# A change to a kernel

A Trainium2 kernel in raw Bass. Each change is traced through the code before it is run; then its result is given, and at the end why.

## The reference

~~~python
import numpy as np
import jax
import jax.numpy as jnp
def _softmax(x, axis=-1):
    return jax.nn.softmax(x, axis=axis)
def _gelu(x):
    return jax.nn.gelu(x, approximate=True)
def _silu(x):
    return jax.nn.silu(x)
def _sigmoid(x):
    return jax.nn.sigmoid(x)
def _layernorm(x, axis=-1, eps=1e-05):
    m = jnp.mean(x, axis=axis, keepdims=True)
    v = jnp.var(x, axis=axis, keepdims=True)
    return (x - m) / jnp.sqrt(v + eps)
def _scatter_add(tgt, idx, src, axis=0):
    return tgt.at[idx].add(src)
def _segment_sum(src, seg, n):
    return jax.ops.segment_sum(src, seg, n)
kernel_name = 'mk_xattn_seq_d2_seqx_r4_de951d'
def setup_inputs(seed: int=0):
    np.random.seed(seed)
    _w = jnp.asarray
    def _rec_inputs():
        import jax
        import jax.numpy as jnp
        _rk = jax.random.key(seed)
        x = -0.000125 + 0.9999 * jax.random.normal(jax.random.fold_in(_rk, 1), (4, 512, 1024), jnp.float32)
        _lenS = 512 - jax.random.randint(jax.random.fold_in(_rk, 7), (4,), 0, max(1, 512 // 4) + 1, jnp.int32)
        _lenS2 = 64 - jax.random.randint(jax.random.fold_in(_rk, 8), (4,), 0, max(1, 64 // 4) + 1, jnp.int32)
        _ctx_4096P = jax.random.normal(jax.random.fold_in(_rk, 11), (4, 16, 1024), jnp.float32)
        _ctx_4096c = jax.random.dirichlet(jax.random.fold_in(_rk, 511), 0.3 * jnp.ones((16,), jnp.float32), (4, 64))
        _ctx_4096t = jnp.einsum('bsk,bkd->bsd', _ctx_4096c, _ctx_4096P)
        _ctx_4096t = _ctx_4096t * jax.lax.rsqrt(jnp.mean(jnp.square(_ctx_4096t)) + 1e-12) * 0.953939
        ctx_4096 = 3.56107e-06 + 0.0156241 * (_ctx_4096t + 0.3 * jax.random.normal(jax.random.fold_in(_rk, 611), (4, 64, 1024), jnp.float32))
        _validS = jnp.arange(512)[None, :] < _lenS[:, None]
        _validS2 = jnp.arange(64)[None, :] < _lenS2[:, None]
        _causal = jnp.tril(jnp.ones((512, 512), dtype=bool))
        mask_BxS2_ik0 = jnp.where(jnp.broadcast_to(_validS2[:, :], (4, 64)), 0, 1).astype(jnp.int32)
        return (x, ctx_4096, mask_BxS2_ik0)
    x, ctx_4096, mask_BxS2_ik0 = _rec_inputs()
    def _L0_xattn_setup():
        import jax, jax.numpy as jnp
        import numpy as np
        R = 64
        SCALING = 32.0 / R
        key = jax.random.key(seed)
        k1, k2, k3, k4 = jax.random.split(key, 4)
        B, S, H, NA, NB = (4, 512, 1024, 4, 8)
        x = jax.random.normal(k1, (B, S, H), dtype=jnp.float32)
        lora_A = jax.random.normal(k2, (NA, R, H), dtype=jnp.float32) * (1.0 / np.sqrt(H))
        lora_B = jax.random.normal(k3, (NB, H, R), dtype=jnp.float32) * (1.0 / np.sqrt(R))
        router_W = jax.random.normal(k4, (NB, H), dtype=jnp.float32) * (1.0 / np.sqrt(H))
        router_b = jnp.zeros((NB,), dtype=jnp.float32)
        return {'x': x, 'lora_A': lora_A, 'lora_B': lora_B, 'router_W': router_W, 'router_b': router_b}
    _L0_xattn_all = _L0_xattn_setup()
    _L0_xattn_in = {k: v for k, v in _L0_xattn_all.items() if k in ('lora_B', 'router_W', 'router_b')}
    del _L0_xattn_all
    def _L1_xattn_setup():
        import jax, jax.numpy as jnp
        import numpy as np
        H = 1024
        NH = 32
        HD = H // NH
        key = jax.random.key(seed)
        ks = jax.random.split(key, 12)
        B, L, V = (2, 256, 256)
        s = 1.0 / np.sqrt(H)
        return {'hidden_states': jax.random.normal(ks[0], (B, L, H), jnp.float32), 'vision_features': jax.random.normal(ks[1], (B, V, H), jnp.float32), 'attention_mask': jax.random.randint(ks[2], (B, V), 0, 2, jnp.int32), 'Wq': jax.random.normal(ks[3], (H, H), jnp.float32) * s, 'bq': jnp.zeros((H,), jnp.float32), 'Wk': jax.random.normal(ks[4], (H, H), jnp.float32) * s, 'bk': jnp.zeros((H,), jnp.float32), 'Wv': jax.random.normal(ks[5], (H, H), jnp.float32) * s, 'bv': jnp.zeros((H,), jnp.float32), 'Wo': jax.random.normal(ks[6], (H, H), jnp.float32) * s, 'bo': jnp.zeros((H,), jnp.float32), 'ln_g': jnp.ones((H,), jnp.float32), 'ln_b': jnp.zeros((H,), jnp.float32)}
    _L1_xattn_all = _L1_xattn_setup()
    _L1_xattn_in = {k: v for k, v in _L1_xattn_all.items() if k in ('Wq', 'bq', 'Wk', 'bk', 'Wv', 'bv', 'Wo', 'bo', 'ln_g', 'ln_b')}
    del _L1_xattn_all
    return {'x': x, 'ctx_4096': ctx_4096, 'mask_BxS2_ik0': mask_BxS2_ik0, 'L0_xattn_lora_B': _L0_xattn_in['lora_B'], 'L0_xattn_router_W': _L0_xattn_in['router_W'], 'L0_xattn_router_b': _L0_xattn_in['router_b'], 'L1_xattn_Wq': _L1_xattn_in['Wq'], 'L1_xattn_bq': _L1_xattn_in['bq'], 'L1_xattn_Wk': _L1_xattn_in['Wk'], 'L1_xattn_bk': _L1_xattn_in['bk'], 'L1_xattn_Wv': _L1_xattn_in['Wv'], 'L1_xattn_bv': _L1_xattn_in['bv'], 'L1_xattn_Wo': _L1_xattn_in['Wo'], 'L1_xattn_bo': _L1_xattn_in['bo'], 'L1_xattn_ln_g': _L1_xattn_in['ln_g'], 'L1_xattn_ln_b': _L1_xattn_in['ln_b']}
def reference(x, ctx_4096, mask_BxS2_ik0, L0_xattn_lora_B, L0_xattn_router_W, L0_xattn_router_b, L1_xattn_Wq, L1_xattn_bq, L1_xattn_Wk, L1_xattn_bk, L1_xattn_Wv, L1_xattn_bv, L1_xattn_Wo, L1_xattn_bo, L1_xattn_ln_g, L1_xattn_ln_b):
    import jax
    import jax.numpy as jnp
    def _L0_xattn_ref(x, lora_A, lora_B, router_W, router_b):
        import jax, jax.numpy as jnp
        import numpy as np
        R = 64
        SCALING = 32.0 / R
        logits = jnp.einsum('bsh,nh->bsn', x, router_W) + router_b
        w = jax.nn.softmax(logits, axis=-1)
        a_sum = jnp.einsum('bsh,arh->bsr', x, lora_A)
        y = jnp.einsum('bsr,nhr->bsnh', a_sum, lora_B)
        upd = jnp.einsum('bsn,bsnh->bsh', w, y)
        out = x + SCALING * upd
        return jnp.nan_to_num(out, nan=0.0, posinf=10000.0, neginf=-10000.0)
    def _L1_xattn_ref(hidden_states, vision_features, attention_mask, Wq, bq, Wk, bk, Wv, bv, Wo, bo, ln_g, ln_b):
        import jax, jax.numpy as jnp
        import numpy as np
        H = 1024
        NH = 32
        HD = H // NH
        B, L, _ = hidden_states.shape
        Vn = vision_features.shape[1]
        Q = (hidden_states @ Wq.T + bq).reshape(B, L, NH, HD)
        K = (vision_features @ Wk.T + bk).reshape(B, Vn, NH, HD)
        Vv = (vision_features @ Wv.T + bv).reshape(B, Vn, NH, HD)
        scores = jnp.einsum('blhd,bvhd->bhlv', Q, K) / np.sqrt(HD).astype(np.float32)
        mask = (attention_mask != 0)[:, None, None, :]
        scores = jnp.where(mask, scores, -jnp.inf)
        attn = jax.nn.softmax(scores, axis=-1)
        ctx = jnp.einsum('bhlv,bvhd->blhd', attn, Vv).reshape(B, L, H)
        attn_out = ctx @ Wo.T + bo
        x = hidden_states + attn_out
        mu = jnp.mean(x, axis=-1, keepdims=True)
        var = jnp.mean(jnp.square(x - mu), axis=-1, keepdims=True)
        return (x - mu) / jnp.sqrt(var + 1e-05) * ln_g + ln_b
    x = _L0_xattn_ref(x, ctx_4096, L0_xattn_lora_B, L0_xattn_router_W, L0_xattn_router_b)
    x = _L1_xattn_ref(x, ctx_4096, mask_BxS2_ik0, L1_xattn_Wq, L1_xattn_bq, L1_xattn_Wk, L1_xattn_bk, L1_xattn_Wv, L1_xattn_bv, L1_xattn_Wo, L1_xattn_bo, L1_xattn_ln_g, L1_xattn_ln_b)
    return x
_drawn_inputs = setup_inputs
def setup_inputs(seed=0):
    import zlib
    import numpy as np
    out = dict(_drawn_inputs(seed))
    spreads = {'L0_xattn_router_b': (0.0, 0.567),
     'L1_xattn_bq': (0.0, 0.8),
     'L1_xattn_bk': (0.0, 0.8),
     'L1_xattn_bv': (0.0, 0.1),
     'L1_xattn_bo': (0.0, 0.1),
     'L1_xattn_ln_g': (1.0, 0.2),
     'L1_xattn_ln_b': (0.0, 0.1)}
    factors = {'L1_xattn_Wq': 8.0, 'L1_xattn_Wk': 8.0, 'L1_xattn_Wv': 6.226}
    for name, (base, spread) in spreads.items():
        noise = np.random.default_rng([zlib.crc32(name.encode()), seed]).standard_normal(out[name].shape)
        drawn = base * np.exp(spread * noise) if base else spread * noise
        out[name] = jnp.asarray(drawn.astype(out[name].dtype))
    for name, factor in factors.items():
        out[name] = (out[name] * factor).astype(out[name].dtype)
    return out
~~~

## The kernel

This version passes the check below. Parts that the changes do not touch are left out, as marked.

~~~python
from contextlib import ExitStack
import concourse.bass as bass
from concourse import mybir
F32 = mybir.dt.float32
F32R = mybir.dt.float32r
I32 = mybir.dt.int32
U8 = mybir.dt.uint8
ALU = mybir.AluOpType
ACT = mybir.ActivationFunctionType
AX_X = mybir.AxisListType.X
P = 128
NB = 4
TOK = 512
H = 1024
KC = H // P
U = 256
UB = TOK // U
TU = U // P
CB = UB * KC
NH = 32
HD = H // NH
HPC = P // HD
V = 64
R = 64
NR = 8
RC = NR * R // P
LOG = R + NR
SCALE = float(HD) ** -0.5
LORA_SCALE = 32.0 / R
FAR = 3.0e38
EPS = 1e-5
def live(i, n, per):
    return n < per and (not isinstance(i, int) or i * per + n >= 0)
def wait(eng, sem, value):
    if not isinstance(value, int) or value > 0:
        eng.wait_ge(sem, value)
def xattn_kernel(nc, xT, ctxT, mask, BT, rWT, rb, WqT, bq, WkT, bk, WvT, bv, WoT, bo, ln_g, ln_b, out):
# ... lines 38 to 41 left out
    hn_d = nc.dram_tensor("h_rows", (NB, UB, U, H), F32, kind="Internal").ap()
    q_d = nc.dram_tensor("q_cols", (NB, UB, KC // 2, P, 2 * U), F32, kind="Internal").ap()
# ... lines 44 to 46 left out
    with ExitStack() as ctx:
        def sb(name, shape, dt=F32, stack=ctx):
            return stack.enter_context(nc.sbuf_tensor(name, shape, dt))
        def sem(name):
            return ctx.enter_context(nc.semaphore(name))
        ident = sb("ident", [P, P])
        bq_c = sb("bq_c", [P, KC])
        bk_c = sb("bk_c", [P, KC])
        bv_c = sb("bv_c", [P, KC])
        eps_c = sb("eps_c", [P, 1])
        mask_i = sb("mask_i", [P, NB * V], I32)
        mask_f = sb("mask_f", [P, NB, V])
        n_set = sb("n_set", [P, NB])
# ... lines 60 to 73 left out
        kbd_hi = sb("kbd_hi", [P, KC, HPC * V], F32R)
        kbd_lo = sb("kbd_lo", [P, KC, HPC * V], F32R)
        vbd_hi = sb("vbd_hi", [P, KC, 2, P], F32R)
        vbd_lo = sb("vbd_lo", [P, KC, 2, P], F32R)
# ... lines 78 to 93 left out
        k_b = sb("k_b", [P, KC, V], F32, region3)
        v_b = sb("v_b", [P, KC, 2, HD], F32, region3)
# ... lines 96 to 98 left out
        h_t = [sb(f"h_t{k}", [P, U], F32, region4) for k in range(4)]
# ... lines 100 to 114 left out
        g_b = sb("g_b", [P, H])
        lb_b = sb("lb_b", [P, H])
# ... lines 117 to 119 left out
        z_sb = [sb(f"z_sb{k}", [P, H]) for k in range(2)]
# ... lines 121 to 123 left out
        mask_b = sb("mask_b", [P, V])
        stats = sb("stats", [P, 2, 6])
        mv = sb("mv", [P, 2])
        sdev = sb("sdev", [P, 1])
        rstd = sb("rstd", [P, 1])
        ps = ctx.enter_context(nc.psum_tensor("ps", [P, 8, 512], F32))
        ps_al = ps[:, 0, 0:TU * LOG].rearrange("p (t n) -> p t n", t=TU)
        ps_u = [ps[:, 1, :], ps[:, 2, :]]
        ps_up = [ps[:, 3, 0:U], ps[:, 4, 0:U]]
        ps_hn = ps[:, 5, 0:U]
        ps_q = [ps[:, 6, 0:U], ps[:, 7, 0:U]]
        ps_kv = [ps[:, 6, :], ps[:, 7, :]]
        ps_s = [ps[:, 0, :], ps[:, 1, :]]
# ... lines 137 to 139 left out
        ident_set, ident_ready = sem("ident_set"), sem("ident_ready")
# ... lines 141 to 147 left out
        al_mm, route, route_exp = sem("al_mm"), sem("route"), sem("route_exp")
# ... lines 149 to 152 left out
        hn_mm, hn_copied = sem("hn_mm"), sem("hn_copied")
# ... lines 154 to 157 left out
        khi_done, klo_done, vhi_done, vlo_done = sem("khi_done"), sem("klo_done"), sem("vhi_done"), sem("vlo_done")
# ... lines 159 to 161 left out
        s_mm, s_scaled, max_done, sub_done = sem("s_mm"), sem("s_scaled"), sem("max_done"), sem("sub_done")
        exp_done, sum_done, inv_done, p_ready = sem("exp_done"), sem("sum_done"), sem("inv_done"), sem("p_ready")
        pt_mm, phi_done, plo_done = sem("pt_mm"), sem("phi_done"), sem("plo_done")
        pv_mm, chi_done, clo_done = sem("pv_mm"), sem("chi_done"), sem("clo_done")
        o_mm, z_ready, bn_done, ag_done = sem("o_mm"), sem("z_ready"), sem("bn_done"), sem("ag_done")
        sd_done, rstd_done, norm_done = sem("sd_done"), sem("rstd_done"), sem("norm_done")
        gain_done, out_ready = sem("gain_done"), sem("out_ready")
        res_in = [sem(f"res_in{k}") for k in range(2)]
        out_stored = [sem(f"out_stored{k}") for k in range(2)]
        ALL = NB * CB
        def phase_a_over(eng):
            for k in range(2):
                eng.wait_ge(q_stored[k], 16 * ALL // 4)
                eng.wait_ge(hn_stored[k], 16 * ALL // 4)
        UNIT_A = ["route", "q0", "q1", "q2", "expand", "u0", "u1", "q3", "u2", "q4", "u3", "u4", "q5", "u5",
                  "q6", "u6", "u7", "q7", "flush"]
        def run_unit_a(i, p, stages):
            for what in UNIT_A:
                if what[0] == "q":
# ... lines 181 to 187 left out
        def run_phase_a(eng, stages):
            for p in range(UB):
                run_unit_a(0, p, stages)
            with eng.Fori(1, NB) as i:
                for p in range(UB):
                    run_unit_a(i, p, stages)
            run_unit_a(NB - 1, UB, stages)
        def run_phase_b(eng, step):
            for i in range(2):
                for m in range(CB):
                    step(i, m)
            with eng.Fori(2, NB) as i:
                for m in range(CB):
                    step(i, m)
            for m in range(CB, 2 * CB):
                step(NB - 1, m)
        def output_group(m):
            p, c = m // KC, m % KC
            return (4 * (p - 1) + (c - 4) // 2, c % 2) if c >= 4 else (4 * (p - 2) + 2 + c // 2, c % 2)
        block = ctx.enter_context(nc.Block())
        @block.sync
        def _(sp):
# ... lines 210 to 263 left out
            sp.dma_start(g_b[:], ln_g.unsqueeze(0).to_broadcast([P, H])).then_inc(gain_in, 16)
            sp.dma_start(lb_b[:], ln_b.unsqueeze(0).to_broadcast([P, H])).then_inc(gain_in, 16)
            sp.wait_ge(v_mm, 4)
            sp.wait_ge(k_out, KC)
            def load_k(i):
                wait(sp, klo_done, 4 * i)
                sp.dma_start(k_b[:], k_all[:, i, :, :]).then_inc(kv_in, 16)
            def load_v(i):
                sp.wait_ge(v_out, 16)
                wait(sp, vlo_done, 4 * i)
                sp.dma_start(v_b[:].rearrange("p c s d -> p (c s) d"), v_all[:, i, :, :]).then_inc(kv_in, 16)
            def load_q(i, m):
                p, g = m // KC, (m % KC) // 2
                wait(sp, qlo_done, i * CB + m - 2)
                sp.dma_start(q_raw[g % 2][:].rearrange("p a n -> p (a n)"), q_d[i, p, g]).then_inc(q_in[g % 2], 16)
            def load_res(i, n):
                wait(sp, z_ready, 8 * i + 2 * n - 2)
                sp.dma_start(res[n % 2][:], hn_tiles[4 * i + n]).then_inc(res_in[n % 2], 16)
            def store_out(i, n):
                wait(sp, out_ready, 4 * i + n + 1)
                sp.dma_start(out_v[4 * i + n], z_sb[n % 2][:]).then_inc(out_stored[n % 2], 16)
            sp.wait_ge(stage_lo, RC + 2 * KC)
            def step(i, m):
                p, c = m // KC, m % KC
                if m == 0:
                    load_k(i)
                    load_v(i)
                if c % 2 == 0 and live(i, m, CB):
                    load_q(i, m)
                for at, load, n in ((2, True, 2 * (p - 1)), (6, True, 2 * (p - 1) + 1),
                                    (5, False, 2 * (p - 2)), (7, False, 2 * (p - 2) + 1)):
                    if c == at and live(i, n, 4):
                        (load_res if load else store_out)(i, n)
            run_phase_b(sp, step)
            for k in range(2):
                sp.wait_ge(out_stored[k], 16 * NB * 2)
        @block.tensor
        def _(pe):
            def three(dst, pairs, first=True, last=True):
                n = len(pairs)
                for j, (lh, ll, rh, rl) in enumerate(pairs):
                    pe.matmul(dst, lh, rh, start=(first and j == 0), stop=False)
                    pe.matmul(dst, lh, rl, start=False, stop=False)
                    mm = pe.matmul(dst, ll, rh, start=False, stop=(last and j == n - 1))
                return mm
# ... lines 309 to 316 left out
            def u_transposed(i, p):
                for t in range(TU):
                    n = TU * p + t
                    wait(pe, u_ready, TU * UB * i + n + 1)
                    wait(pe, ulo_done, TU * UB * i + n - 1)
                    for j in range(RC):
                        mm = pe.transpose(ps_u[t][:, j * P:(j + 1) * P],
                                          u_sb[t][:].rearrange("p n r -> p (n r)")[:, j * P:(j + 1) * P], ident[:])
                    mm.then_inc(ut_mm, 1)
            def h_rows(i, m):
                wait(pe, h_ready, i * CB + m + 1)
                wait(pe, hn_copied, i * CB + m)
                for t in range(TU):
                    mm = pe.transpose(ps_hn[:, t * P:(t + 1) * P], h_t[m % 4][:, t * P:(t + 1) * P], ident[:])
                mm.then_inc(hn_mm, 1)
            def update(i, m):
                c = m % KC
                wait(pe, ulo_done, TU * UB * i + TU * (m // KC + 1))
                wait(pe, t_ready, i * CB + m - 1)
                cols = slice(c * P, (c + 1) * P)
                three(ps_up[c % 2], [(b_hi[:, j, cols], b_lo[:, j, cols], u_hi[:, j, :], u_lo[:, j, :])
                                     for j in range(RC)]).then_inc(up_mm, 1)
                if c >= 2:
                    h_rows(i, m - 2)
            def last_h_rows(i, p):
                h_rows(i, KC * p + 6)
                h_rows(i, KC * p + 7)
# ... lines 344 to 361 left out
                    pe.wait_ge(stage_lo, RC + KC)
                query(i, m)
            run_phase_a(pe, {"route": route_once, "expand": expand, "update": update, "query": query_in_turn,
                             "flush": last_h_rows})
            pe.wait_ge(ctx_again, 16)
            pe.wait_ge(wk_in, 16)
            for c in range(KC):
# ... lines 369 to 387 left out
            def scores(i, m):
                c = m % KC
                wait(pe, qlo_done, i * CB + m + 1)
                wait(pe, klo_done, 4 * (i + m // CB + 1))
                wait(pe, s_scaled, i * CB + m - 1)
                for t in range(TU):
                    rows = slice(t * P, (t + 1) * P)
# ... lines 395 to 397 left out
            def p_transposed(i, m):
# ... lines 399 to 401 left out
                for g in range(2):
                    for t in range(TU):
                        mm = pe.transpose(ps_t[c % 2][:, g, t * P:(t + 1) * P],
                                          s_sb[c % 4][:, HPC * t + 2 * g:HPC * t + 2 * g + 2, :].rearrange("p h v -> p (h v)"),
                                          ident[:])
                mm.then_inc(pt_mm, 1)
            def context(i, m):
                c = m % KC
                wait(pe, plo_done, i * CB + m + 1)
                wait(pe, vlo_done, 4 * (i + m // CB + 1))
                wait(pe, clo_done, i * CB + m - 1)
                three(ps_v[c % 2], [(vbd_hi[:, c, g, :], vbd_lo[:, c, g, :], p_hi[c % 2][:, g, :], p_lo[c % 2][:, g, :])
                                    for g in range(2)]).then_inc(pv_mm, 1)
            def projection(i, n, part):
                u, t, half = (n // 4) % UB, (n % 4) // 2, n % 2
                if part == 0:
                    wait(pe, clo_done, i * CB + KC * (n // 4 + 1))
                    wait(pe, z_ready, 8 * i + n - 1)
                rows, cols = slice(t * P, (t + 1) * P), slice(half * 512, (half + 1) * 512)
                mm = three(ps_o[n % 2], [(act_hi[u][:, k, rows], act_lo[u][:, k, rows], w_hi[:, k, cols], w_lo[:, k, cols])
# ... lines 422 to 438 left out
        def _(dve):
# ... lines 440 to 511 left out
            def copy_h_rows(i, m):
                c = m % KC
                wait(dve, hn_mm, i * CB + m + 1)
                wait(dve, hn_stored[c // 2 % 2], i * 64 + 32 * (m // KC) + 16 * (c // 4))
                dve.tensor_tensor(hn_sb[c // 2 % 2][:, :, P * (c % 2):P * (c % 2) + P],
                                  ps_hn.rearrange("p (t n) -> p t n", t=TU),
                                  bo_b[:, c * P:(c + 1) * P].unsqueeze(1).to_broadcast([P, TU, P]), ALU.add).then_inc(hn_copied, 1)
            def update(i, m):
                c = m % KC
                add_x(i, m)
                if c >= 2:
                    h_low(i, m - 2)
                if c >= 1:
                    keep_finite(i, m - 1)
                if c >= 3:
                    copy_h_rows(i, m - 3)
                if isinstance(i, int) and i == 0 and m < KC:
                    split_low(RC + m)
            def flush(i, p):
                m = KC * p + KC - 1
                h_low(i, m - 1)
                keep_finite(i, m)
                copy_h_rows(i, m - 2)
                h_low(i, m)
                copy_h_rows(i, m - 1)
                copy_h_rows(i, m)
            run_phase_a(dve, {"route": router, "expand": u_low, "update": update, "query": lambda i, m: None,
                              "flush": flush})
            for n in range(KC):
                split_low(RC + KC + n)
            phase_a_over(dve)
# ... lines 543 to 547 left out
                    for s in range(2):
                        dve.tensor_copy(v_all[64 * s:64 * s + 64, b, half * 8:half * 8 + 8, :],
                                        src[:, :, s, :]).then_inc(v_out, 1)
            def k_low(i):
                wait(dve, khi_done, 4 * i + 4)
                for j in range(HPC):
                    rows, cols = slice(HD * j, HD * j + HD), slice(V * j, V * j + V)
                    dve.tensor_tensor(kbd_lo[rows, :, cols], k_b[rows, :, :], kbd_hi[rows, :, cols],
                                      ALU.subtract).then_inc(klo_done, 1)
            def v_low(i):
                wait(dve, vhi_done, 4 * i + 4)
                for s in range(2):
                    for g in range(2):
                        rows, cols = slice(64 * s, 64 * s + 64), slice(64 * g + HD * s, 64 * g + HD * s + HD)
                        dve.tensor_tensor(vbd_lo[rows, :, g, cols], v_b[rows, :, g, :], vbd_hi[rows, :, g, cols],
                                          ALU.subtract).then_inc(vlo_done, 1)
            def set_mask(i):
                wait(dve, s_scaled, i * CB)
                dve.tensor_copy(mask_b[:], mask_f[:, i, :]).then_inc(mask_set, 1)
# ... lines 567 to 577 left out
            def sum_and_inverse(i, m):
                c = m % KC
                wait(dve, exp_done, i * CB + m + 1)
                wait(dve, inv_done, i * CB + m)
                dve.tensor_reduce(s_sum[:], s_sb[c % 4][:], AX_X, ALU.add).then_inc(sum_done, 1)
                wait(dve, sum_done, i * CB + m + 1)
                wait(dve, p_ready, i * CB + m - 1)
                dve.reciprocal(s_inv[c % 2][:], s_sum[:]).then_inc(inv_done, 1)
            def p_low(i, m):
                wait(dve, phi_done, i * CB + m + 1)
                dve.tensor_tensor(p_lo[m % 2][:], ps_t[m % 2], p_hi[m % 2][:], ALU.subtract).then_inc(plo_done, 1)
            def ctx_low(i, m):
                c, u = m % KC, (m // KC) % UB
                wait(dve, chi_done, i * CB + m + 1)
                dve.scalar_tensor_tensor(act_lo[u][:, c, :], ps_v[c % 2], bv_c[:, c:c + 1], act_hi[u][:, c, :],
                                         ALU.add, ALU.subtract).then_inc(clo_done, 1)
# ... lines 594 to 605 left out
            def moments(i, n):
                dve.wait_ge(mask_step, 6)
                wait(dve, bn_done, 8 * i + 2 * n + 2)
                dve.bn_aggr(mv[:], stats[:].rearrange("p a b -> p (a b)")).then_inc(ag_done, 1)
            def normalise(i, n):
                z = z_sb[n % 2]
                wait(dve, sd_done, 4 * i + n + 1)
                dve.reciprocal(rstd[:], sdev[:]).then_inc(rstd_done, 1)
                wait(dve, rstd_done, 4 * i + n + 1)
                dve.tensor_scalar(z[:], z[:], mv[:, 0:1], rstd[:, 0:1], ALU.subtract, ALU.mult).then_inc(norm_done, 1)
            def step(i, m):
                p, c = m // KC, m % KC
                if live(i, m - 1, CB):
                    scale_and_max(i, m - 1)
                if m == 0:
                    set_mask(i)
                    k_low(i)
                if live(i, m - 2, CB):
                    sum_and_inverse(i, m - 2)
                if live(i, m - 3, CB):
                    p_low(i, m - 3)
                if live(i, m - 4, CB):
                    ctx_low(i, m - 4)
                if m == 3:
                    v_low(i)
                for at, n in ((6, 4 * (p - 1)), (0, 4 * (p - 2) + 1), (2, 4 * (p - 2) + 2), (4, 4 * (p - 2) + 3)):
                    if c == at and live(i, n, 8):
                        residual(i, n)
                for at, stage_, n in ((0, moments, 2 * (p - 2)), (1, normalise, 2 * (p - 2)),
                                      (4, moments, 2 * (p - 2) + 1), (5, normalise, 2 * (p - 2) + 1)):
                    if c == at and live(i, n, 4):
                        stage_(i, n)
            run_phase_b(dve, step)
        @block.scalar
        def _(act):
# ... lines 641 to 665 left out
            def update(i, m):
                if m % KC >= 1:
                    h_high(i, m - 1)
                if isinstance(i, int) and i == 0 and m < KC:
                    split_high(RC + m)
            def flush(i, p):
                h_high(i, KC * p + KC - 1)
            act.wait_ge(small_in, 112)
            run_phase_a(act, {"route": router_exp, "expand": u_high, "update": update, "query": copy_q, "flush": flush})
            act.wait_ge(q_mm, ALL)
            phase_a_over(act)
            for c in range(KC):
                split_high(RC + KC + c)
                act.wait_ge(k_mm, c + 1)
                act.activation(k_all[:, :, c, :], ps_kv[c % 2][:, 0:NB * V].rearrange("p (b v) -> p b v", b=NB),
                               ACT.Identity, bias=bk_c[:, c:c + 1]).then_inc(k_out, 1)
            act.wait_ge(zeroed, 4)
            def k_high(i):
                wait(act, kv_in, 32 * i + 32)
                wait(act, s_mm, i * CB)
                for j in range(HPC):
                    rows, cols = slice(HD * j, HD * j + HD), slice(V * j, V * j + V)
                    act.activation(kbd_hi[rows, :, cols], k_b[rows, :, :], ACT.Copy).then_inc(khi_done, 1)
            def v_high(i):
                wait(act, pv_mm, i * CB)
                for s in range(2):
                    for g in range(2):
                        rows, cols = slice(64 * s, 64 * s + 64), slice(64 * g + HD * s, 64 * g + HD * s + HD)
                        act.activation(vbd_hi[rows, :, g, cols], v_b[rows, :, g, :], ACT.Copy).then_inc(vhi_done, 1)
            def q_high(i, m):
                g = m % KC // 2
                wait(act, q_in[g % 2], i * 64 + 16 * (m // 4 + 1))
                wait(act, s_mm, i * CB + m - 1)
                act.activation(q_hi[m % 2][:], q_raw[g % 2][:, m % 2, :], ACT.Copy).then_inc(qhi_done, 1)
            def exponential(i, m):
                wait(act, sub_done, i * CB + m + 1)
                act.activation(s_sb[m % 4][:], s_sb[m % 4][:], ACT.Exp).then_inc(exp_done, 1)
# ... lines 703 to 706 left out
            def ctx_high(i, m):
                c, u = m % KC, (m // KC) % UB
                wait(act, pv_mm, i * CB + m + 1)
                if c == 0:
                    wait(act, o_mm, 8 * i + 4 * (m // KC - 1))
                act.activation(act_hi[u][:, c, :], ps_v[c % 2], ACT.Identity, bias=bv_c[:, c:c + 1]).then_inc(chi_done, 1)
            def deviation(i, n):
                wait(act, ag_done, 4 * i + n + 1)
                wait(act, rstd_done, 4 * i + n)
                act.activation(sdev[:], mv[:, 1:2], ACT.Sqrt, bias=eps_c[:, 0:1]).then_inc(sd_done, 1)
            def step(i, m):
                p, c = m // KC, m % KC
                if live(i, m, CB):
                    q_high(i, m)
                if m == 0:
                    k_high(i)
                if live(i, m - 3, CB):
                    p_high(i, m - 3)
                if live(i, m - 1, CB):
                    exponential(i, m - 1)
                if live(i, m - 4, CB):
                    ctx_high(i, m - 4)
                if m == 3:
                    v_high(i)
                for at, n in ((0, 2 * (p - 2)), (4, 2 * (p - 2) + 1)):
                    if c == at and live(i, n, 4):
                        deviation(i, n)
            run_phase_b(act, step)
        @block.gpsimd
        def _(pool):
            pool.memset(ident[:], 0.0).then_inc(ident_set, 1)
            pool.memset(eps_c[:], EPS).then_inc(ident_set, 1)
            pool.wait_ge(ident_set, 2)
            pool.affine_select(out=ident[:], in_=ident[:], compare_op=ALU.not_equal, fill=1.0, base=0,
                               pattern=[[-1, P]], channel_multiplier=1).then_inc(ident_ready, 1)
            def expand(i, p):
                for t in range(TU):
                    wait(pool, route, 7 * (UB * i + p) + 7)
# ... lines 745 to 747 left out
            def signs(i, m):
                wait(pool, sign_step, 2 * (i * CB + m) + 2)
                wait(pool, hn_mm, i * CB + m - 3)
                wait(pool, hlo_done, i * CB + m - 3)
                pool.tensor_tensor(h_t[m % 4][:], pos[m % 2][:], neg[m % 2][:], ALU.add).then_inc(sign_ready, 1)
            run_phase_a(pool, {"route": lambda i, p: None, "expand": expand, "update": signs,
                               "query": lambda i, m: None, "flush": lambda i, p: None})
            pool.wait_ge(k_mm, KC)
            for z in (kbd_hi, kbd_lo, vbd_hi, vbd_lo):
                pool.memset(z[:].bitcast(F32), 0.0).then_inc(zeroed, 1)
            pool.wait_ge(gain_in, 32)
            def q_low(i, m):
# ... lines 760 to 766 left out
            def normalise_p(i, m):
                wait(pool, inv_done, i * CB + m + 1)
                pool.tensor_tensor(s_sb[m % 4][:], s_sb[m % 4][:],
                                   s_inv[m % 2][:].unsqueeze(2).to_broadcast([P, TU * HPC, V]), ALU.mult).then_inc(p_ready, 1)
            def gain(i, n):
                z = z_sb[n % 2]
                wait(pool, norm_done, 4 * i + n + 1)
                pool.tensor_tensor(z[:], z[:], g_b[:], ALU.mult).then_inc(gain_done, 1)
            def shift(i, n):
                z = z_sb[n % 2]
                wait(pool, gain_done, 4 * i + n + 1)
                pool.tensor_tensor(z[:], z[:], lb_b[:], ALU.add).then_inc(out_ready, 1)
            def step(i, m):
                p, c = m // KC, m % KC
                if live(i, m, CB):
                    q_low(i, m)
                if live(i, m - 1, CB):
                    subtract_max(i, m - 1)
                if live(i, m - 2, CB):
                    normalise_p(i, m - 2)
                for at, stage_, n in ((2, gain, 2 * (p - 2)), (3, shift, 2 * (p - 2)),
                                      (5, gain, 2 * (p - 2) + 1), (6, shift, 2 * (p - 2) + 1)):
                    if c == at and live(i, n, 4):
                        stage_(i, n)
            run_phase_b(pool, step)
def kernel(x, ctx_4096, mask_BxS2_ik0, L0_xattn_lora_B, L0_xattn_router_W, L0_xattn_router_b, L1_xattn_Wq, L1_xattn_bq,
           L1_xattn_Wk, L1_xattn_bk, L1_xattn_Wv, L1_xattn_bv, L1_xattn_Wo, L1_xattn_bo, L1_xattn_ln_g, L1_xattn_ln_b):
# ... lines 794 to 799 left out
    def columns(a):
        return lay(np.asarray(a).reshape(KC, P), 1, 0)
# ... lines 802 to 814 left out
    args = [nc.dram_tensor(n, a.shape, mybir.dt.from_np(a.dtype), kind="ExternalInput").ap() for n, a in arrays.items()]
    out = nc.dram_tensor("out", (NB, TOK, H), F32, kind="ExternalOutput").ap()
# ... lines 817 to 820 left out
~~~

## The check

Each version is built for the chip and then run in the instruction-level simulator with its race detector on. The run must end, and the outputs must be finite and agree with the reference within bounds. A version can fail by a data race, a semaphore race, a deadlock, NaN or inf, wrong values, a read of memory that it has not written, or a refusal by the build. The simulator fills memory that was never written with NaN and refuses most reads of bytes that still belong to an earlier tile. The race detector takes semaphore waits and drains, with what follows from them, as order. Queue order serves between TensorE's matmuls and transposes, except in the row-tile case below; on another engine it does not order a compute instruction's write after an earlier compute instruction's read, whatever the distance. It also counts as data races, when nothing orders them, two engines on one PSUM bank and 32-partition quadrant, reads included; two matmuls from different row tiles of one tiling mode into one bank and quadrant; and two Pool instructions in which different Q7 cores both read or both write the same 16 partitions, the cores being counted from each operand's start partition. A wait on an engine's compute instruction covers its earlier compute instructions. Most reads of SBUF or PSUM bytes last written under another tensor's name are refused, padding included.

## Change 1, to the kernel above

~~~diff
--- before.py
+++ after.py
@@ -53,7 +53,6 @@
         bq_c = sb("bq_c", [P, KC])
         bk_c = sb("bk_c", [P, KC])
         bv_c = sb("bv_c", [P, KC])
-        eps_c = sb("eps_c", [P, 1])
         mask_i = sb("mask_i", [P, NB * V], I32)
         mask_f = sb("mask_f", [P, NB, V])
         n_set = sb("n_set", [P, NB])
@@ -124,13 +123,12 @@
         mask_b = sb("mask_b", [P, V])
         stats = sb("stats", [P, 2, 6])
         mv = sb("mv", [P, 2])
-        sdev = sb("sdev", [P, 1])
         rstd = sb("rstd", [P, 1])
         ps = ctx.enter_context(nc.psum_tensor("ps", [P, 8, 512], F32))
         ps_al = ps[:, 0, 0:TU * LOG].rearrange("p (t n) -> p t n", t=TU)
         ps_u = [ps[:, 1, :], ps[:, 2, :]]
         ps_up = [ps[:, 3, 0:U], ps[:, 4, 0:U]]
-        ps_hn = ps[:, 5, 0:U]
+        ps_hn = [ps[:, 5, 0:U], ps[:, 2, 0:U]]
         ps_q = [ps[:, 6, 0:U], ps[:, 7, 0:U]]
         ps_kv = [ps[:, 6, :], ps[:, 7, :]]
         ps_s = [ps[:, 0, :], ps[:, 1, :]]
@@ -164,7 +162,7 @@
         pt_mm, phi_done, plo_done = sem("pt_mm"), sem("phi_done"), sem("plo_done")
         pv_mm, chi_done, clo_done = sem("pv_mm"), sem("chi_done"), sem("clo_done")
         o_mm, z_ready, bn_done, ag_done = sem("o_mm"), sem("z_ready"), sem("bn_done"), sem("ag_done")
-        sd_done, rstd_done, norm_done = sem("sd_done"), sem("rstd_done"), sem("norm_done")
+        rstd_done, norm_done = sem("rstd_done"), sem("norm_done")
         gain_done, out_ready = sem("gain_done"), sem("out_ready")
         res_in = [sem(f"res_in{k}") for k in range(2)]
         out_stored = [sem(f"out_stored{k}") for k in range(2)]
@@ -173,8 +171,8 @@
             for k in range(2):
                 eng.wait_ge(q_stored[k], 16 * ALL // 4)
                 eng.wait_ge(hn_stored[k], 16 * ALL // 4)
-        UNIT_A = ["route", "q0", "q1", "q2", "expand", "u0", "u1", "q3", "u2", "q4", "u3", "u4", "q5", "u5",
-                  "q6", "u6", "u7", "q7", "flush"]
+        UNIT_A = ["route", "q0", "q1", "expand", "q2", "u0", "u1", "q3", "u2", "q4", "u3", "u4", "q5", "u5",
+                  "q6", "u6", "u7", "flush", "q7", "rows"]
         def run_unit_a(i, p, stages):
             for what in UNIT_A:
                 if what[0] == "q":
@@ -201,6 +199,7 @@
                     step(i, m)
             for m in range(CB, 2 * CB):
                 step(NB - 1, m)
+        PLACE = (("k", 0, 0), ("v", 1, 0), ("k", 2, 1), ("v", 4, 1))
         def output_group(m):
             p, c = m // KC, m % KC
             return (4 * (p - 1) + (c - 4) // 2, c % 2) if c >= 4 else (4 * (p - 2) + 2 + c // 2, c % 2)
@@ -266,11 +265,11 @@
             sp.wait_ge(v_mm, 4)
             sp.wait_ge(k_out, KC)
             def load_k(i):
-                wait(sp, klo_done, 4 * i)
+                wait(sp, klo_done, 8 * i)
                 sp.dma_start(k_b[:], k_all[:, i, :, :]).then_inc(kv_in, 16)
             def load_v(i):
                 sp.wait_ge(v_out, 16)
-                wait(sp, vlo_done, 4 * i)
+                wait(sp, vlo_done, 8 * i)
                 sp.dma_start(v_b[:].rearrange("p c s d -> p (c s) d"), v_all[:, i, :, :]).then_inc(kv_in, 16)
             def load_q(i, m):
                 p, g = m // KC, (m % KC) // 2
@@ -280,7 +279,7 @@
                 wait(sp, z_ready, 8 * i + 2 * n - 2)
                 sp.dma_start(res[n % 2][:], hn_tiles[4 * i + n]).then_inc(res_in[n % 2], 16)
             def store_out(i, n):
-                wait(sp, out_ready, 4 * i + n + 1)
+                wait(sp, out_ready, 8 * i + 2 * n + 2)
                 sp.dma_start(out_v[4 * i + n], z_sb[n % 2][:]).then_inc(out_stored[n % 2], 16)
             sp.wait_ge(stage_lo, RC + 2 * KC)
             def step(i, m):
@@ -291,10 +290,11 @@
                 if c % 2 == 0 and live(i, m, CB):
                     load_q(i, m)
                 for at, load, n in ((2, True, 2 * (p - 1)), (6, True, 2 * (p - 1) + 1),
-                                    (5, False, 2 * (p - 2)), (7, False, 2 * (p - 2) + 1)):
+                                    (4, False, 2 * (p - 2)), (0, False, 2 * (p - 3) + 1)):
                     if c == at and live(i, n, 4):
                         (load_res if load else store_out)(i, n)
             run_phase_b(sp, step)
+            store_out(NB - 1, 3)
             for k in range(2):
                 sp.wait_ge(out_stored[k], 16 * NB * 2)
         @block.tensor
@@ -319,15 +319,16 @@
                     n = TU * p + t
                     wait(pe, u_ready, TU * UB * i + n + 1)
                     wait(pe, ulo_done, TU * UB * i + n - 1)
+                    wait(pe, hn_copied, i * CB + KC * p)
                     for j in range(RC):
                         mm = pe.transpose(ps_u[t][:, j * P:(j + 1) * P],
                                           u_sb[t][:].rearrange("p n r -> p (n r)")[:, j * P:(j + 1) * P], ident[:])
                     mm.then_inc(ut_mm, 1)
             def h_rows(i, m):
                 wait(pe, h_ready, i * CB + m + 1)
-                wait(pe, hn_copied, i * CB + m)
+                wait(pe, hn_copied, i * CB + m - 1)
                 for t in range(TU):
-                    mm = pe.transpose(ps_hn[:, t * P:(t + 1) * P], h_t[m % 4][:, t * P:(t + 1) * P], ident[:])
+                    mm = pe.transpose(ps_hn[m % 2][:, t * P:(t + 1) * P], h_t[m % 4][:, t * P:(t + 1) * P], ident[:])
                 mm.then_inc(hn_mm, 1)
             def update(i, m):
                 c = m % KC
@@ -362,7 +363,7 @@
                     pe.wait_ge(stage_lo, RC + KC)
                 query(i, m)
             run_phase_a(pe, {"route": route_once, "expand": expand, "update": update, "query": query_in_turn,
-                             "flush": last_h_rows})
+                             "flush": lambda i, p: None, "rows": last_h_rows})
             pe.wait_ge(ctx_again, 16)
             pe.wait_ge(wk_in, 16)
             for c in range(KC):
@@ -388,7 +389,7 @@
             def scores(i, m):
                 c = m % KC
                 wait(pe, qlo_done, i * CB + m + 1)
-                wait(pe, klo_done, 4 * (i + m // CB + 1))
+                wait(pe, klo_done, 8 * i + 8 * (m // CB) + (8 if c >= 4 else 4))
                 wait(pe, s_scaled, i * CB + m - 1)
                 for t in range(TU):
                     rows = slice(t * P, (t + 1) * P)
@@ -408,14 +409,15 @@
             def context(i, m):
                 c = m % KC
                 wait(pe, plo_done, i * CB + m + 1)
-                wait(pe, vlo_done, 4 * (i + m // CB + 1))
+                wait(pe, vlo_done, 8 * i + 8 * (m // CB) + (8 if c >= 4 else 4))
                 wait(pe, clo_done, i * CB + m - 1)
                 three(ps_v[c % 2], [(vbd_hi[:, c, g, :], vbd_lo[:, c, g, :], p_hi[c % 2][:, g, :], p_lo[c % 2][:, g, :])
                                     for g in range(2)]).then_inc(pv_mm, 1)
             def projection(i, n, part):
                 u, t, half = (n // 4) % UB, (n % 4) // 2, n % 2
+                if n % 4 == 0:
+                    wait(pe, clo_done, i * CB + KC * (n // 4) + 4 * part + 4)
                 if part == 0:
-                    wait(pe, clo_done, i * CB + KC * (n // 4 + 1))
                     wait(pe, z_ready, 8 * i + n - 1)
                 rows, cols = slice(t * P, (t + 1) * P), slice(half * 512, (half + 1) * 512)
                 mm = three(ps_o[n % 2], [(act_hi[u][:, k, rows], act_lo[u][:, k, rows], w_hi[:, k, cols], w_lo[:, k, cols])
@@ -514,7 +516,7 @@
                 wait(dve, hn_mm, i * CB + m + 1)
                 wait(dve, hn_stored[c // 2 % 2], i * 64 + 32 * (m // KC) + 16 * (c // 4))
                 dve.tensor_tensor(hn_sb[c // 2 % 2][:, :, P * (c % 2):P * (c % 2) + P],
-                                  ps_hn.rearrange("p (t n) -> p t n", t=TU),
+                                  ps_hn[c % 2].rearrange("p (t n) -> p t n", t=TU),
                                   bo_b[:, c * P:(c + 1) * P].unsqueeze(1).to_broadcast([P, TU, P]), ALU.add).then_inc(hn_copied, 1)
             def update(i, m):
                 c = m % KC
@@ -533,10 +535,11 @@
                 keep_finite(i, m)
                 copy_h_rows(i, m - 2)
                 h_low(i, m)
-                copy_h_rows(i, m - 1)
-                copy_h_rows(i, m)
+            def last_h_rows(i, p):
+                copy_h_rows(i, KC * p + 6)
+                copy_h_rows(i, KC * p + 7)
             run_phase_a(dve, {"route": router, "expand": u_low, "update": update, "query": lambda i, m: None,
-                              "flush": flush})
+                              "flush": flush, "rows": last_h_rows})
             for n in range(KC):
                 split_low(RC + KC + n)
             phase_a_over(dve)
@@ -548,18 +551,20 @@
                     for s in range(2):
                         dve.tensor_copy(v_all[64 * s:64 * s + 64, b, half * 8:half * 8 + 8, :],
                                         src[:, :, s, :]).then_inc(v_out, 1)
-            def k_low(i):
-                wait(dve, khi_done, 4 * i + 4)
+            def k_low(i, half):
+                cs = slice(4 * half, 4 * half + 4)
+                wait(dve, khi_done, 8 * i + 4 * half + 4)
                 for j in range(HPC):
                     rows, cols = slice(HD * j, HD * j + HD), slice(V * j, V * j + V)
-                    dve.tensor_tensor(kbd_lo[rows, :, cols], k_b[rows, :, :], kbd_hi[rows, :, cols],
+                    dve.tensor_tensor(kbd_lo[rows, cs, cols], k_b[rows, cs, :], kbd_hi[rows, cs, cols],
                                       ALU.subtract).then_inc(klo_done, 1)
-            def v_low(i):
-                wait(dve, vhi_done, 4 * i + 4)
+            def v_low(i, half):
+                cs = slice(4 * half, 4 * half + 4)
+                wait(dve, vhi_done, 8 * i + 4 * half + 4)
                 for s in range(2):
                     for g in range(2):
                         rows, cols = slice(64 * s, 64 * s + 64), slice(64 * g + HD * s, 64 * g + HD * s + HD)
-                        dve.tensor_tensor(vbd_lo[rows, :, g, cols], v_b[rows, :, g, :], vbd_hi[rows, :, g, cols],
+                        dve.tensor_tensor(vbd_lo[rows, cs, g, cols], v_b[rows, cs, g, :], vbd_hi[rows, cs, g, cols],
                                           ALU.subtract).then_inc(vlo_done, 1)
             def set_mask(i):
                 wait(dve, s_scaled, i * CB)
@@ -609,25 +614,24 @@
                 dve.bn_aggr(mv[:], stats[:].rearrange("p a b -> p (a b)")).then_inc(ag_done, 1)
             def normalise(i, n):
                 z = z_sb[n % 2]
-                wait(dve, sd_done, 4 * i + n + 1)
-                dve.reciprocal(rstd[:], sdev[:]).then_inc(rstd_done, 1)
-                wait(dve, rstd_done, 4 * i + n + 1)
-                dve.tensor_scalar(z[:], z[:], mv[:, 0:1], rstd[:, 0:1], ALU.subtract, ALU.mult).then_inc(norm_done, 1)
+                wait(dve, ag_done, 4 * i + n + 1)
+                dve.tensor_scalar(rstd[:], mv[:, 1:2], EPS, -0.5, ALU.add, ALU.mult).then_inc(rstd_done, 1)
+                dve.scalar_tensor_tensor(z[:], z[:], mv[:, 0:1], g_b[:], ALU.subtract, ALU.mult).then_inc(gain_done, 1)
             def step(i, m):
                 p, c = m // KC, m % KC
+                if live(i, m - 2, CB):
+                    sum_and_inverse(i, m - 2)
+                if live(i, m - 5, CB):
+                    ctx_low(i, m - 5)
                 if live(i, m - 1, CB):
                     scale_and_max(i, m - 1)
+                if live(i, m - 3, CB):
+                    p_low(i, m - 3)
                 if m == 0:
                     set_mask(i)
-                    k_low(i)
-                if live(i, m - 2, CB):
-                    sum_and_inverse(i, m - 2)
-                if live(i, m - 3, CB):
-                    p_low(i, m - 3)
-                if live(i, m - 4, CB):
-                    ctx_low(i, m - 4)
-                if m == 3:
-                    v_low(i)
+                for place, at, half in PLACE:
+                    if m == at:
+                        (k_low if place == "k" else v_low)(i, half)
                 for at, n in ((6, 4 * (p - 1)), (0, 4 * (p - 2) + 1), (2, 4 * (p - 2) + 2), (4, 4 * (p - 2) + 3)):
                     if c == at and live(i, n, 8):
                         residual(i, n)
@@ -671,7 +675,8 @@
             def flush(i, p):
                 h_high(i, KC * p + KC - 1)
             act.wait_ge(small_in, 112)
-            run_phase_a(act, {"route": router_exp, "expand": u_high, "update": update, "query": copy_q, "flush": flush})
+            run_phase_a(act, {"route": router_exp, "expand": u_high, "update": update, "query": copy_q, "flush": flush,
+                              "rows": lambda i, p: None})
             act.wait_ge(q_mm, ALL)
             phase_a_over(act)
             for c in range(KC):
@@ -680,18 +685,20 @@
                 act.activation(k_all[:, :, c, :], ps_kv[c % 2][:, 0:NB * V].rearrange("p (b v) -> p b v", b=NB),
                                ACT.Identity, bias=bk_c[:, c:c + 1]).then_inc(k_out, 1)
             act.wait_ge(zeroed, 4)
-            def k_high(i):
+            def k_high(i, half):
+                cs = slice(4 * half, 4 * half + 4)
                 wait(act, kv_in, 32 * i + 32)
-                wait(act, s_mm, i * CB)
+                wait(act, s_mm, i * CB - 4 + 4 * half)
                 for j in range(HPC):
                     rows, cols = slice(HD * j, HD * j + HD), slice(V * j, V * j + V)
-                    act.activation(kbd_hi[rows, :, cols], k_b[rows, :, :], ACT.Copy).then_inc(khi_done, 1)
-            def v_high(i):
-                wait(act, pv_mm, i * CB)
+                    act.activation(kbd_hi[rows, cs, cols], k_b[rows, cs, :], ACT.Copy).then_inc(khi_done, 1)
+            def v_high(i, half):
+                cs = slice(4 * half, 4 * half + 4)
+                wait(act, pv_mm, i * CB - 4 + 4 * half)
                 for s in range(2):
                     for g in range(2):
                         rows, cols = slice(64 * s, 64 * s + 64), slice(64 * g + HD * s, 64 * g + HD * s + HD)
-                        act.activation(vbd_hi[rows, :, g, cols], v_b[rows, :, g, :], ACT.Copy).then_inc(vhi_done, 1)
+                        act.activation(vbd_hi[rows, cs, g, cols], v_b[rows, cs, g, :], ACT.Copy).then_inc(vhi_done, 1)
             def q_high(i, m):
                 g = m % KC // 2
                 wait(act, q_in[g % 2], i * 64 + 16 * (m // 4 + 1))
@@ -710,33 +717,32 @@
                 if c == 0:
                     wait(act, o_mm, 8 * i + 4 * (m // KC - 1))
                 act.activation(act_hi[u][:, c, :], ps_v[c % 2], ACT.Identity, bias=bv_c[:, c:c + 1]).then_inc(chi_done, 1)
-            def deviation(i, n):
-                wait(act, ag_done, 4 * i + n + 1)
-                wait(act, rstd_done, 4 * i + n)
-                act.activation(sdev[:], mv[:, 1:2], ACT.Sqrt, bias=eps_c[:, 0:1]).then_inc(sd_done, 1)
+            def spread(i, n):
+                z = z_sb[n % 2]
+                wait(act, rstd_done, 4 * i + n + 1)
+                wait(act, gain_done, 4 * i + n + 1)
+                act.activation(z[:], z[:], ACT.Identity, scale=rstd[:, 0:1]).then_inc(norm_done, 1)
             def step(i, m):
                 p, c = m // KC, m % KC
+                if live(i, m - 5, CB):
+                    ctx_high(i, m - 5)
                 if live(i, m, CB):
                     q_high(i, m)
-                if m == 0:
-                    k_high(i)
                 if live(i, m - 3, CB):
                     p_high(i, m - 3)
+                for place, at, half in PLACE:
+                    if m == at:
+                        (k_high if place == "k" else v_high)(i, half)
                 if live(i, m - 1, CB):
                     exponential(i, m - 1)
-                if live(i, m - 4, CB):
-                    ctx_high(i, m - 4)
-                if m == 3:
-                    v_high(i)
-                for at, n in ((0, 2 * (p - 2)), (4, 2 * (p - 2) + 1)):
+                for at, n in ((1, 2 * (p - 2)), (5, 2 * (p - 2) + 1)):
                     if c == at and live(i, n, 4):
-                        deviation(i, n)
+                        spread(i, n)
             run_phase_b(act, step)
         @block.gpsimd
         def _(pool):
             pool.memset(ident[:], 0.0).then_inc(ident_set, 1)
-            pool.memset(eps_c[:], EPS).then_inc(ident_set, 1)
-            pool.wait_ge(ident_set, 2)
+            pool.wait_ge(ident_set, 1)
             pool.affine_select(out=ident[:], in_=ident[:], compare_op=ALU.not_equal, fill=1.0, base=0,
                                pattern=[[-1, P]], channel_multiplier=1).then_inc(ident_ready, 1)
             def expand(i, p):
@@ -751,7 +757,8 @@
                 wait(pool, hlo_done, i * CB + m - 3)
                 pool.tensor_tensor(h_t[m % 4][:], pos[m % 2][:], neg[m % 2][:], ALU.add).then_inc(sign_ready, 1)
             run_phase_a(pool, {"route": lambda i, p: None, "expand": expand, "update": signs,
-                               "query": lambda i, m: None, "flush": lambda i, p: None})
+                               "query": lambda i, m: None, "flush": lambda i, p: None,
+                               "rows": lambda i, p: None})
             pool.wait_ge(k_mm, KC)
             for z in (kbd_hi, kbd_lo, vbd_hi, vbd_lo):
                 pool.memset(z[:].bitcast(F32), 0.0).then_inc(zeroed, 1)
@@ -768,26 +775,23 @@
                 wait(pool, inv_done, i * CB + m + 1)
                 pool.tensor_tensor(s_sb[m % 4][:], s_sb[m % 4][:],
                                    s_inv[m % 2][:].unsqueeze(2).to_broadcast([P, TU * HPC, V]), ALU.mult).then_inc(p_ready, 1)
-            def gain(i, n):
-                z = z_sb[n % 2]
+            def shift(i, n, half):
+                cols = slice(half * 512, (half + 1) * 512)
+                z = z_sb[n % 2][:, cols]
                 wait(pool, norm_done, 4 * i + n + 1)
-                pool.tensor_tensor(z[:], z[:], g_b[:], ALU.mult).then_inc(gain_done, 1)
-            def shift(i, n):
-                z = z_sb[n % 2]
-                wait(pool, gain_done, 4 * i + n + 1)
-                pool.tensor_tensor(z[:], z[:], lb_b[:], ALU.add).then_inc(out_ready, 1)
+                pool.tensor_tensor(z, z, lb_b[:, cols], ALU.add).then_inc(out_ready, 1)
             def step(i, m):
                 p, c = m // KC, m % KC
+                if live(i, m - 2, CB):
+                    normalise_p(i, m - 2)
                 if live(i, m, CB):
                     q_low(i, m)
                 if live(i, m - 1, CB):
                     subtract_max(i, m - 1)
-                if live(i, m - 2, CB):
-                    normalise_p(i, m - 2)
-                for at, stage_, n in ((2, gain, 2 * (p - 2)), (3, shift, 2 * (p - 2)),
-                                      (5, gain, 2 * (p - 2) + 1), (6, shift, 2 * (p - 2) + 1)):
+                for at, n, half in ((2, 2 * (p - 2), 0), (3, 2 * (p - 2), 1),
+                                    (6, 2 * (p - 2) + 1, 0), (7, 2 * (p - 2) + 1, 1)):
                     if c == at and live(i, n, 4):
-                        stage_(i, n)
+                        shift(i, n, half)
             run_phase_b(pool, step)
 def kernel(x, ctx_4096, mask_BxS2_ik0, L0_xattn_lora_B, L0_xattn_router_W, L0_xattn_router_b, L1_xattn_Wq, L1_xattn_bq,
            L1_xattn_Wk, L1_xattn_bk, L1_xattn_Wv, L1_xattn_bv, L1_xattn_Wo, L1_xattn_bo, L1_xattn_ln_g, L1_xattn_ln_b):
~~~

### Trace

1. The hunks in order:
   - `eps_c` and `sdev` go.
   - `ps_hn` becomes two slots, bank 5 and bank 2 (the bank of `ps_u[1]`).
   - `sd_done` goes.
   - `UNIT_A` moves `expand` before `q2`, `flush` before `q7`, and adds `rows`.
   - `PLACE` is added; `klo_done`, `khi_done`, `vlo_done` and `vhi_done` count 8 per batch.
   - `store_out` waits on `out_ready` 8 per batch; odd stores move a slot later, with a final `store_out(NB - 1, 3)`.
   - PE: `u_transposed` gains a `hn_copied` wait, `h_rows` alternates slots, `scores` and `context` wait per half, and `projection` waits by part.
   - DVE: `copy_h_rows` alternates, `last_h_rows` is added, `k_low` and `v_low` are halved, `normalise` is rewritten, `step` is reordered.
   - ACT: `k_high` and `v_high` are halved, `deviation` becomes `spread`, `ctx_high` lags by 5.
   - Pool: `eps_c` memset goes, `gain` goes, `shift` is halved, `step` is reordered.

2. `ps_hn` banks. `h_rows(m)` waits `hn_copied >= i*CB + m - 1`, so copies 0..m-2 are done and the slot of parity m is free. The DVE meanwhile reads the other bank. Does bank 2 meet `ps_u[1]`? In a unit, `update` waits `ulo_done` for both t before any `h_rows`, so both split reads of `ps_u` are past. In the next unit, `u_transposed` waits `hn_copied >= i*CB + KC*p`, which covers all eight earlier copies; for p=1, i=0 it is 8. Closed.

3. `rows` order. The last PE transposes are m=6 and 7, after `flush`. `flush` copies m-2 (5), then `last_h_rows` copies 6 and 7. PE transpose 6 needs copy 4, made in the update of m=7; transpose 7 needs copy 5, made in `flush`. No cycle appears. `run_unit_a` and `query` are partly left out, so their dispatch is not guessed.

4. K halves. `k_high(i, 0)` waits `s_mm >= 16i - 4`: chunks 0..3 were last used at m=8..11, a count of 12 in the batch. Half 1 waits 16i, covering chunks 4..7 at m=12..15. `k_low` follows `khi_done` 8i+4 and 8i+8, so `kbd_lo` inherits that order. `scores` waits 8i+4 for c<4 and 8i+8 for c>=4; m=8 with c=0 needs only half 0. `load_k(i)` waits `klo_done >= 8i`, so both halves have been read; ACT's reads come before through `khi_done`. Closed.

5. V halves follow the same arithmetic with `pv_mm`. `v_high(i, 1)` at m=4 needs context 15 of the batch before. On ACT, `ctx_high(m - 5)` at that step also needs it, and now precedes `q_high(m)`. Would PE need `q_high(20)` before context 15? The PE `step` line is left out; the old ACT issued `ctx_high(m - 4)` at step m, so PE must reach context m-4 having only q up to m. Context 15 then belongs at step 19 or before, needing only q up to 19. No cycle is shown.

6. Stores. Tiles per batch reach `out_ready` 2 each, and `8i + 2n + 2` is both halves. Odd tiles store at c=0 with `n = 2(p-3)+1`: for i=2, p=0 this is -5, global tile 3. In the tail p=2 gives -1 (tile 11), p=3 gives 1 (tile 13), and the final call gives tile 15. Each z slot has 8 stores, as `16 * NB * 2` expects.

7. `g_b` is now read on the DVE. Its load raises `gain_in`, awaited only on Pool. Pool's `wait_ge(gain_in, 32)` precedes `subtract_max`, whose `sub_done` ACT awaits, and the DVE awaits `exp_done`. The chain orders the load before `normalise`.

8. `mv` and z on the DVE. `moments` waits `bn_done` 8i+2n+2, whose instructions come after the preceding `normalise`, so the `mv` reads are covered. The z update follows `ag_done`, after the statistics.

9. `rstd` reuse. ACT's `spread(n)` reads it; `normalise(n+1)` overwrites it with only `wait(dve, ag_done, ...)`. In steady steps, at c=5 `sum_and_inverse` waits `exp_done` of m-2, issued in ACT step m-1, after `spread` at c=1. In the tail, normalise of tile 1 at m=21 is covered by `ctx_low(15)` at m=20, whose `chi_done` follows `spread` at 17.
   For tile 2 at m=25, those DVE waits have stopped; `spread` of tile 1 sits at ACT step 21. The printed lines show no order; `residual`, partly left out, has waits that could supply one. This stays a possible race, not a settled one.

10. What does `rstd` hold? The old path was `ACT.Sqrt` with bias `eps_c`, then `dve.reciprocal`, giving 1/sqrt(var+eps). The new line is `dve.tensor_scalar(rstd[:], mv[:, 1:2], EPS, -0.5, ALU.add, ALU.mult)`. That is (var + 1e-5) * -0.5. For var = 1 it gives -0.500005, where the reference needs about 0.999995; for var = 4 it gives -2.0 instead of 0.5.

11. Can a later stage mend it? `scalar_tensor_tensor` makes (z - mean) * g. `spread` is `ACT.Identity, scale=rstd[:, 0:1]`, a plain multiplication; the Trainium skill (ScalarE: Activation LUTs) states func(scale*in + bias). `shift` adds `lb_b`. No root or reciprocal remains. The output is -(var+eps)/2 * (z - mean) * g + b: sign reversed and magnitude wrong for every row. Everything stays finite.

12. Remaining operands. The activation scale is a [P, 1] fp32 SBUF operand, which the same page allows. Pool's `shift` uses only SBUF. `ident_set` 1 matches the single memset left before `affine_select`.

13. Weighing. The `rstd` formula gives finite wrong output on every schedule and every tile. The tail reuse of `rstd` is a possible race that depends on partly hidden waits of `residual`. The certain fault ranks first: the forecast is wrong values, with a data race as the alternative.

Verdict before the run: it gives wrong values (chance of passing: 2 in 100).

### Result

The version gave wrong values.

~~~text
output 0 (4, 512, 1024): relative error 1.557e+00 (under 2e-2 is asked for); farthest at (2, 247, 119): -4.350357532501221 for 8.041985511779785
~~~

## Trying a fix

Step 10 found it: relative error 1.557e+00 against 2e-2, with -4.350 for 8.042 at (2, 247, 119), follows the `EPS, -0.5` line of `normalise`. Its second operation must be a power. The wait closes step 9's possible overwrite of `rstd`.

~~~diff
--- before.py
+++ after.py
@@ -616,5 +616,6 @@
                 z = z_sb[n % 2]
                 wait(dve, ag_done, 4 * i + n + 1)
-                dve.tensor_scalar(rstd[:], mv[:, 1:2], EPS, -0.5, ALU.add, ALU.mult).then_inc(rstd_done, 1)
+                wait(dve, norm_done, 4 * i + n)
+                dve.tensor_scalar(rstd[:], mv[:, 1:2], EPS, -0.5, ALU.add, ALU.pow).then_inc(rstd_done, 1)
                 dve.scalar_tensor_tensor(z[:], z[:], mv[:, 0:1], g_b[:], ALU.subtract, ALU.mult).then_inc(gain_done, 1)
             def step(i, m):
~~~

The power gives 1/sqrt(var + EPS), the factor that `spread` multiplies in. The new wait counts the `spread` calls of all earlier tiles, the last of which stands four steps before in the ACT order, so no cycle is expected. The risks are a refusal of `ALU.pow` by the build and a fault in a left-out line that the wrong values hid. Both look small, since the first run ended and reached the comparison. Chance of passing: 90 in 100.

The patched version was refused by the build.

~~~text
DOES NOT COMPILE: (TensorScalarPtr: I-5188)Source Kernel "kernel:"File "kernel.py",line 619 [INTERNAL_ERROR] [NCC_IXCG864] ISA check failed
 6# 0x000055C1A335C59B in bin/walrus_driver
[cut]
~~~

### A second try, on top of the first

The first cause, a missing power of -0.5, stands; its patch fell short, because the build refused the instruction before anything ran. The message, cut after its frames, names a TensorScalarPtr at line 619 with an ISA check failed. Counted from the hunk header at 614, that is the `rstd` line of `normalise`. With `ALU.mult` the same operands had built, so `ALU.pow` there is what is refused. A repair has to build the root from instructions that already passed: ACT's Sqrt and the DVE's reciprocal. The DVE adds EPS into `rstd`, ACT takes the root in place, and the DVE inverts it. This needs `sd_done` back and two counts of `rstd_done` per tile, while `eps_c` and `sdev` stay gone and `spread` keeps the final scaling.

~~~diff
--- before.py
+++ after.py
@@ -163,5 +163,5 @@
         pv_mm, chi_done, clo_done = sem("pv_mm"), sem("chi_done"), sem("clo_done")
         o_mm, z_ready, bn_done, ag_done = sem("o_mm"), sem("z_ready"), sem("bn_done"), sem("ag_done")
-        rstd_done, norm_done = sem("rstd_done"), sem("norm_done")
+        sd_done, rstd_done, norm_done = sem("sd_done"), sem("rstd_done"), sem("norm_done")
         gain_done, out_ready = sem("gain_done"), sem("out_ready")
         res_in = [sem(f"res_in{k}") for k in range(2)]
@@ -617,6 +617,8 @@
                 wait(dve, ag_done, 4 * i + n + 1)
                 wait(dve, norm_done, 4 * i + n)
-                dve.tensor_scalar(rstd[:], mv[:, 1:2], EPS, -0.5, ALU.add, ALU.pow).then_inc(rstd_done, 1)
+                dve.tensor_scalar(rstd[:], mv[:, 1:2], EPS, 1.0, ALU.add, ALU.mult).then_inc(rstd_done, 1)
                 dve.scalar_tensor_tensor(z[:], z[:], mv[:, 0:1], g_b[:], ALU.subtract, ALU.mult).then_inc(gain_done, 1)
+                wait(dve, sd_done, 4 * i + n + 1)
+                dve.reciprocal(rstd[:], rstd[:]).then_inc(rstd_done, 1)
             def step(i, m):
                 p, c = m // KC, m % KC
@@ -721,5 +723,7 @@
             def spread(i, n):
                 z = z_sb[n % 2]
-                wait(act, rstd_done, 4 * i + n + 1)
+                wait(act, rstd_done, 8 * i + 2 * n + 1)
+                act.activation(rstd[:], rstd[:], ACT.Sqrt).then_inc(sd_done, 1)
+                wait(act, rstd_done, 8 * i + 2 * n + 2)
                 wait(act, gain_done, 4 * i + n + 1)
                 act.activation(z[:], z[:], ACT.Identity, scale=rstd[:, 0:1]).then_inc(norm_done, 1)
~~~

`rstd` becomes 1/sqrt(var + EPS). Each handover has a wait: `rstd_done` at 8i+2n+1, `sd_done` at 4i+n+1, `rstd_done` at 8i+2n+2, and `norm_done` before the next tile overwrites it. The second `rstd_done` increment follows ACT's first wait, so the count is not racing. ACT still waits in `spread` for the DVE's step of the same number, and the DVE now waits there for ACT's Sqrt of that step; the DVE's add stands before its `sd_done` wait and the Sqrt before ACT's second `rstd_done` wait, so no new cycle is expected. A hidden fault in left-out lines remains the main risk. Chance of passing: 88 in 100.

The patched version passed the check.

The pass confirms that adding EPS, a Sqrt on ACT and a reciprocal give the right values; the patched version was not run on a chip. The patch cures the fault. It brings back `sd_done` and a root on ACT, so the DVE again waits for ACT inside `normalise`. The `norm_done` wait was not tested alone. The first try's "must be a power" is too strong: the patch that passed uses none. The second try's "has to build the root from instructions that already passed" is too strong as well: the runs show one repair that works, not that no other would.

## Why change 1 failed

The deciding rule is that every stage between the variance and the output has to compose to (z - mean) / sqrt(var + eps) * g + b. It comes from the reference and from ACTIVATE's func(scale * in + bias), stated by the Trainium skill (ScalarE: Activation LUTs). Before the change, `deviation` and `dve.reciprocal` supplied the root and its inverse. A chip would write the wrong numbers too, without an error.

The trace in hindsight. Steps 10 and 11 decided it, and they hold. Step 9's doubt, the `rstd` write for tile 2 after `spread` of tile 1, did not show as a fault: the run reached the comparison with no race reported, though `residual` is left out of the print. In the patched version `normalise` waits for `norm_done` at 4i + n, which `spread` of the earlier tile raises, so that overwrite is ordered there. Step 5 infers the place of context 15 from the old ACT order, since the PE `step` is left out. Step 2 leans on left-out `u_high` and `u_low`, step 7 on `subtract_max`, and step 8 on `residual`. The patched version passed with the lines those steps cleared, which supports them.

To carry over. When a change replaces a square root and reciprocal with other instructions, put one number such as a variance of 4 through every remaining operation up to the output and compare with the reference.
